# Grouped-query cross-attention with top-k masks, followed by two further attention layers

A Trainium2 kernel in raw Bass, and a series of changes to it. Each change is traced through the code, then its result is given.

`phase_a` runs 16 tiles of four batches each; every engine has its own instruction stream, with the first and last tile (on GpSimd only the first) unrolled around a hardware loop. The tensor engine fills PSUM banks with keys, values, queries and scores, the scalar engine copies the first three to SBUF and takes the exponentials of the scores, and the vector engine does the norms, row maxima, the top-20 selection and the residual sums. GpSimd fills constants and computes the reciprocal standard deviations, and the sync engine moves data between HBM and SBUF. Counting semaphores such as `kv_filled`, `kv_evac`, `s_filled` and `zero_done` order the engines, and helpers like `kv(t, n)` turn a position in the program into the fill number from which a wait's count is computed.

## The inputs

The reference program's inputs, by name, type and shape:

~~~text
x: float32 [64, 32, 512]
ctx_4096: float32 [64, 257, 512]
L0_xattn_Wq: float32 [1536, 512]
L0_xattn_Wk: float32 [384, 512]
L0_xattn_Wv: float32 [384, 512]
L0_xattn_Wo: float32 [512, 1536]
L0_attn_wq: float32 [512, 512]
L0_attn_wk: float32 [512, 128]
L0_attn_wv: float32 [512, 128]
L0_attn_wo: float32 [512, 512]
L0_ffn_weight: float32 [512, 512]
L0_ffn_bias: float32 [512]
L0_ffn_lora_A: float32 [3, 16, 512]
L0_ffn_lora_B: float32 [3, 512, 16]
L0_ffn_lora_start_indices: int32 [4]
L1_xattn_conv_w: float32 [1, 2, 7]
L1_xattn_bn_gamma: float32 [1]
L1_xattn_bn_beta: float32 [1]
L1_attn_w_qkv: float32 [768, 512]
L1_attn_b_qkv: float32 [768]
L1_attn_w_o: float32 [512, 256]
L1_attn_b_o: float32 [512]
L1_ffn_W: float32 [512, 512]
L1_ffn_mask: bool [512, 512]
~~~

## The kernel

This version passes the check below. Parts that the changes do not touch are left out, as marked.

~~~python
from contextlib import ExitStack
import numpy as np
import concourse.bass as bass
from concourse import mybir
F32 = mybir.dt.float32
I32 = mybir.dt.int32
U8 = mybir.dt.uint8
ALU = mybir.AluOpType
ACT = mybir.ActivationFunctionType
AX = mybir.AxisListType
P = 128
B, L, D = 64, 32, 512
CTX = 257
DC = D // P
TB = P // L
NT = B // TB
EPS = 1e-5
KVH, G, HD = 4, 4, 96
KW = KVH * HD
NKT = KW // P
S = CTX + L
TAIL = L + 1
XSCALE = 1.0 / float(np.sqrt(np.float32(HD)))
TOPK = 20
GONE = -3.0e38
K_ROWS = [(0, 0, 96), (1, 0, 32), (1, 32, 96), (2, 0, 64), (3, 0, 96), (2, 64, 96)]
PAIRS = [(0, 0, 0, 96), (1, 0, 96, 128), (1, 1, 0, 64), (2, 1, 64, 128), (2, 2, 96, 128), (3, 2, 0, 96)]
PAIRS_OF_HEAD = [[n for n, x in enumerate(PAIRS) if x[0] == g] for g in range(KVH)]
LANES = 4
AKVH, AG, AD = 8, 4, 16
AQ, AKV = AKVH * AG * AD, AKVH * AD
QKH = AKVH * (AG + 1)
ASCALE = 0.25
NLR, BIAS_ROW = 48, 64
L0_LOADS = 14
TAPS = 7
EH, EW = 8, 256
def wait(eng, sem, value):
    if not isinstance(value, int) or value > 0:
        eng.wait_ge(sem, value)
def build_program(nc, a, last_phase=9):
    ctx = ExitStack()
    with ctx:
        def sb(name, shape, dt=F32):
            return ctx.enter_context(nc.sbuf_tensor(name, shape, dt))
        def sem(name):
            return ctx.enter_context(nc.semaphore(name))
        X = sb("X", [P, NT * D])
        mask = sb("mask", [P, DC, B * L], U8)
# ... lines 50 to 58 left out
def dump(nc, a, X):
    with nc.semaphore("dump_out") as out_done, nc.Block() as block:
        @block.sync
        def _(sp):
            sp.dma_start(a["y"].rearrange("t p d -> p t d"), X[:].rearrange("p (t d) -> p t d", d=D)).then_inc(out_done, 16)
            sp.wait_ge(out_done, 16)
def phase_a(nc, a, X, mask, ident, neghalf, x_tile):
    ctx = ExitStack()
    with ctx:
        def sb(name, shape, dt=F32):
            return ctx.enter_context(nc.sbuf_tensor(name, shape, dt))
        def psum(name, shape):
            return ctx.enter_context(nc.psum_tensor(name, shape, F32))
        def sem(name):
            return ctx.enter_context(nc.semaphore(name))
        WqT = sb("WqT", [P, DC, NKT * G * P])
        WkT = sb("WkT", [P, DC, KW])
        WvT = sb("WvT", [P, DC, KW])
        WoT = sb("WoT", [P, NKT * G, D])
        clast = sb("clast", [P, DC, B])
        hid = sb("hid", [P, TB, DC, S])
        xn = sb("xn", [P, D])
        xnT = sb("xnT", [P, DC, P])
        QT = sb("QT", [P, len(PAIRS), TB, G * L])
        KT = sb("KT", [P, 2, NKT, S])
        V = sb("V", [P, 2, 2, KW])
        Vlat = sb("Vlat", [P, KW])
        Vtail = sb("Vtail", [TAIL, TB, KW])
        probs = sb("probs", [P, KVH, S])
        probsT = sb("probsT", [P, 2, 3, P])
        O = sb("O", [P, KW])
        OT = sb("OT", [P, NKT, G, TB, L])
        work = sb("work", [P, DC, CTX])
        top = [sb(f"top{k}", [P, DC, 8]) for k in range(3)]
        top_last = sb("top_last", [P, DC, 8])
        gate = sb("gate", [P, 1])
        rmax = sb("rmax", [P, KVH])
        nmax = sb("nmax", [P, KVH])
        rsum = sb("rsum", [P, 2, KVH])
        rinv = sb("rinv", [P, KVH])
        stats = sb("stats", [P, 6])
        mv = sb("mv", [P, 2])
        veps = sb("veps", [P, 1])
        rstd = sb("rstd", [P, 1])
        vlast_dram = nc.dram_tensor("vlast_dram", [B, KW], F32, kind="Internal").ap()
        psKV = psum("psKV", [P, 2, 512])
        psS = psum("psS", [P, 2, 512])
        psPT = psum("psPT", [P, 2, 512])
        psO = psum("psO", [P, 512])
# ... lines 108 to 115 left out
        ctx_in = [sem(f"ctx_in{j}") for j in range(TB)]
        zero_done = sem("zero_done")
        vlast_filled = sem("vlast_filled")
        vlast_evac = sem("vlast_evac")
        vlast_out = sem("vlast_out")
        vtail_in = sem("vtail_in")
        kv_filled = sem("kv_filled")
        kv_evac = sem("kv_evac")
        s_filled = sem("s_filled")
        rmax_done = sem("rmax_done")
# ... lines 126 to 139 left out
        def kv(t, n):
            if isinstance(t, int) and t == 0 and n < 5:
                return 1 + n
            if isinstance(t, int) and t == -1 and n > 20:
                return 6 + n - 21
            return 4 + 24 * t + n
        def kv_bank(t, n):
            return (kv(t, n) if isinstance(t, int) else n) % 2
        def m_ot(t, j):
# ... lines 149 to 153 left out
        def over_tiles(eng, body):
            body(0, True, False)
            with eng.Fori(1, NT - 1) as t:
                body(t, False, False)
            body(NT - 1, False, True)
        block = ctx.enter_context(nc.Block())
        @block.sync
        def _(sp):
            sp.dma_start(ident[:], a["ident"]).then_inc(const_in, 16)
            x_v = X[:].rearrange("p (t d) -> p t d", d=D)
            sp.dma_start(x_v[:, 0:1], a["x"][:, 0:1]).then_inc(x0_in, 16)
            sp.dma_start(clast[:], a["ctx_last"]).then_inc(const_in, 16)
            sp.dma_start(WvT[:], a["WvT"]).then_inc(wv_in, 16)
            sp.dma_start(WkT[:], a["WkT"]).then_inc(wk_in, 16)
            sp.dma_start(hid[:, 0, :, 0:CTX], a["ctxT"][0]).then_inc(ctx_in[0], 16)
            for c in range(DC):
                sp.dma_start(WqT[:, c], a["WqT"][:, c]).then_inc(wq_in, 16)
            for j in range(1, TB):
                sp.dma_start(hid[:, j, :, 0:CTX], a["ctxT"][j]).then_inc(ctx_in[j], 16)
            sp.dma_start(x_v[:, 1:NT], a["x"][:, 1:NT]).then_inc(x_in, 16)
            sp.dma_start(WoT[:], a["WoT"]).then_inc(wo_in, 16)
            sp.wait_ge(vlast_evac, 1)
            sp.dma_start(vlast_dram, O[0:B, :]).then_inc(vlast_out, 16)
            sp.wait_ge(vlast_out, 16)
            def load_tail(t):
                wait(sp, av_done, 16 * t)
                sp.dma_start(Vtail[0:1, :, :].rearrange("a j n -> a (j n)"),
                             vlast_dram[bass.ts(t, TB), :].rearrange("(a j) n -> a (j n)", a=1)).then_inc(vtail_in, 16)
                wait(sp, kv_evac, kv(t - 1, 20) + 1)
                for j in range(TB):
                    sp.dma_start(Vtail[1:TAIL, j, :], Vlat[L * j:L * j + L, :]).then_inc(vtail_in, 16)
            load_tail(0)
            def body(t, first, last):
                if last:
                    return
                for j in range(TB):
                    sp.wait_ge(kv_filled, kv(t, 5 * j + 4) + 1)
                    sp.wait_ge(topk_step, 8 * (TB * t + j) + 2)
                    sp.dma_start(hid[:, j, :, 0:CTX], a["ctxT"][TB * (t + 1) + j]).then_inc(ctx_in[j], 16)
                load_tail(t + 1)
            over_tiles(sp, body)
        @block.gpsimd
        def _(pool):
            pool.memset(neghalf[:], -0.5).then_inc(zero_done, 1)
            pool.memset(QT[:], 0.0).then_inc(zero_done, 1)
            pool.memset(top_last[:], GONE).then_inc(zero_done, 1)
            pool.wait_ge(zero_done, 3)
            def rstd_of(t):
                wait(pool, xn_ready, t)
                pool.wait_ge(veps_ready, t + 1)
                pool.tensor_tensor(rstd[:], veps[:], neghalf[:], ALU.pow).then_inc(rstd_ready, 1)
            rstd_of(0)
            with pool.Fori(1, NT) as t:
                rstd_of(t)
        @block.tensor
        def _(pe):
            def next_bank(t, n):
                wait(pe, kv_evac, kv(t, n) - 1)
                return psKV[:, kv_bank(t, n), :]
            def xt(t):
                pe.wait_ge(xn_ready, t + 1)
                wait(pe, m_evac, m_xt(t))
                for c in range(DC):
                    mm = pe.transpose(psM[:, P * c:P * c + P], xn[:, P * c:P * c + P], ident[:])
                mm.then_inc(m_filled, 1)
            def v_latents(t):
                out = next_bank(t - 1, 20)
                pe.wait_ge(m_evac, m_xt(t) + 1)
# ... lines 222 to 232 left out
            def k_part(t, j, k):
                out = next_bank(t, 5 * j + k)
                if k == 0:
                    pe.wait_ge(ctx_in[j], 16 * (t + 1))
                    pe.wait_ge(m_evac, m_xt(t) + 1)
                for c in range(DC):
                    mm = pe.matmul(out[:, 0:S], WkT[:, c, P * k:P * k + P], hid[:, j, c, :],
                                   start=(c == 0), stop=(c == DC - 1))
                mm.then_inc(kv_filled, 1)
            def v_part(t, j, s):
                out = next_bank(t, 5 * j + 3 + s)
                for c in range(DC):
                    mm = pe.matmul(out[:, 0:KW], hid[:, j, c, P * s:P * s + P], WvT[:, c, :],
                                   start=(c == 0), stop=(c == DC - 1))
                mm.then_inc(kv_filled, 1)
            def scores(t, j, h):
                b = TB * t + j
                wait(pe, exp_done, 4 * b + 2 * h)
                if h == 0:
                    pe.wait_ge(kv_evac, kv(t, 5 * j + 2) + 1)
                for g in (2 * h, 2 * h + 1):
                    ps = PAIRS_OF_HEAD[g]
                    for n, p in enumerate(ps):
                        mm = pe.matmul(psS[:, g % 2, 0:S], QT[:, p, j, :], KT[:, j % 2, PAIRS[p][1], :],
                                       start=(n == 0), stop=(n == len(ps) - 1))
                mm.then_inc(s_filled, 1)
            def turn_probs(t, j, g):
                at = 4 * (TB * t + j) + g
                pe.wait_ge(exp_done, at + 1)
                wait(pe, pt_evac, at - 1)
                for k, (lo, hi) in enumerate(((0, P), (P, 2 * P), (2 * P, S))):
                    mm = pe.transpose(psPT[0:hi - lo, g % 2, P * k:P * k + P], probs[:, g, lo:hi], ident[:])
                mm.then_inc(pt_filled, 1)
            def values(t, j, g):
                b = TB * t + j
                pe.wait_ge(pt_evac, 4 * b + g + 1)
                if g == 0:
                    pe.wait_ge(kv_evac, kv(t, 5 * j + 4) + 1)
                    pe.wait_ge(vtail_in, 80 * (t + 1))
                    wait(pe, o_evac, b)
                out = psO[:, HD * g:HD * g + HD]
                cols = slice(HD * g, HD * g + HD)
                pe.matmul(out, probsT[:, g % 2, 0, :], V[:, j % 2, 0, cols], start=True, stop=False)
                pe.matmul(out, probsT[:, g % 2, 1, :], V[:, j % 2, 1, cols], start=False, stop=False)
                pe.matmul(out, probsT[0:TAIL, g % 2, 2, :], Vtail[:, j, cols],
                          start=False, stop=True).then_inc(av_done, 1)
            def turn_out(t, j):
                pe.wait_ge(m_evac, m_ot(t, j))
                pe.wait_ge(o_evac, TB * t + j + 1)
                for k in range(NKT):
                    mm = pe.transpose(psM[:, P * k:P * k + P], O[:, P * k:P * k + P], ident[:])
                mm.then_inc(m_filled, 1)
            def project(t):
                pe.wait_ge(m_evac, m_proj(t))
                for n in range(NKT * G):
                    mm = pe.matmul(psM[:], OT[:, n // G, n % G].rearrange("p j q -> p (j q)"), WoT[:, n, :],
                                   start=(n == 0), stop=(n == NKT * G - 1))
                mm.then_inc(m_filled, 1)
            pe.wait_ge(const_in, 32)
            pe.wait_ge(wv_in, 16)
            for c in range(DC):
                mm = pe.matmul(psS[0:B, 0, 0:KW], clast[:, c, :], WvT[:, c, :], start=(c == 0), stop=(c == DC - 1))
            mm.then_inc(vlast_filled, 1)
            xt(0)
# ... lines 297 to 299 left out
            def body(t, first, last):
# ... lines 301 to 307 left out
                if first:
                    pe.wait_ge(wq_in, 64)
                    for k in range(NKT):
                        q(0, k)
                    pe.wait_ge(kv_evac, kv(-1, 23) + 1)
                else:
                    project(t - 1)
# ... lines 315 to 345 left out
                        values(t, j, 1)
                        if not last:
                            q(t + 1, 0)
                        turn_probs(t, j, 2)
                        turn_probs(t, j, 3)
                        if not last:
                            q(t + 1, 1)
                            q(t + 1, 2)
                    values(t, j, 2)
                    values(t, j, 3)
                if first:
                    pe.wait_ge(wo_in, 16)
            over_tiles(pe, body)
            turn_out(NT - 1, TB - 1)
            project(NT - 1)
        @block.scalar
        def _(act):
            def evac_k(t, j, k):
                act.wait_ge(kv_filled, kv(t, 5 * j + k) + 1)
                if k == 0:
                    wait(act, s_filled, 2 * (TB * t + j) - 2)
                act.activation(KT[:, j % 2, k, :], psKV[:, kv_bank(t, 5 * j + k), 0:S], ACT.Copy).then_inc(kv_evac, 1)
            def evac_v(t, j, s):
                act.wait_ge(kv_filled, kv(t, 5 * j + 3 + s) + 1)
                if s == 0:
                    wait(act, av_done, 4 * (TB * t + j) - 4)
                act.activation(V[:, j % 2, s, :], psKV[:, kv_bank(t, 5 * j + 3 + s), 0:KW], ACT.Copy).then_inc(kv_evac, 1)
            def evac_v_latents(t):
                wait(act, vtail_in, 80 * t)
                act.wait_ge(kv_filled, kv(t - 1, 20) + 1)
                act.activation(Vlat[:], psKV[:, kv_bank(t - 1, 20), 0:KW], ACT.Copy).then_inc(kv_evac, 1)
            def evac_q(t, k):
                wait(act, s_filled, 2 * TB * t)
                act.wait_ge(kv_filled, kv(t - 1, 21 + k) + 1)
                src = psKV[:, kv_bank(t - 1, 21 + k), :].rearrange("p (r j q) -> p r j q", r=G, j=TB)
                parts = [n for n, x in enumerate(PAIRS) if x[1] == k]
                for n in parts:
                    lo, hi = PAIRS[n][2:]
                    ins = act.activation(QT[lo:hi, n].rearrange("p j (r q) -> p r j q", r=G), src[lo:hi], ACT.Copy)
                ins.then_inc(kv_evac, 1)
            def exps(t, j, h):
                b = TB * t + j
                act.wait_ge(nmax_ready, 2 * b + h + 1)
                wait(act, pt_filled, 4 * b + 2 * h - 2)
                if h == 0:
                    wait(act, recip_done, b - 1)
                for g in (2 * h, 2 * h + 1):
                    act.activation(probs[:, g, :], psS[:, g % 2, 0:S], ACT.Exp, bias=nmax[:, g:g + 1],
                                   scale=XSCALE, accum_out=rsum[:, j % 2, g:g + 1]).then_inc(exp_done, 1)
            def evac_probs(t, j, g):
                at = 4 * (TB * t + j) + g
                act.wait_ge(pt_filled, at + 1)
                wait(act, av_done, at - 1)
                act.activation(probsT[:, g % 2, 0:2, :].rearrange("p a q -> p (a q)"), psPT[:, g % 2, 0:2 * P], ACT.Copy)
                act.activation(probsT[0:TAIL, g % 2, 2, :], psPT[0:TAIL, g % 2, 2 * P:3 * P],
                               ACT.Copy).then_inc(pt_evac, 1)
            act.wait_ge(vlast_filled, 1)
            act.activation(O[0:B, :], psS[0:B, 0, 0:KW], ACT.Copy).then_inc(vlast_evac, 1)
            evac_v_latents(0)
            def body(t, first, last):
                for k in range(NKT):
                    evac_k(t, 0, k)
                evac_v(t, 0, 0)
                evac_v(t, 0, 1)
                if first:
                    act.wait_ge(zero_done, 3)
                    for k in range(NKT):
                        evac_q(0, k)
                for j in range(TB):
                    exps(t, j, 0)
                    if j < TB - 1:
                        evac_k(t, j + 1, 0)
                        evac_k(t, j + 1, 1)
                    else:
                        evac_v(t, j, 1)
                    evac_probs(t, j, 0)
                    evac_probs(t, j, 1)
                    exps(t, j, 1)
                    if j < TB - 2:
                        evac_k(t, j + 1, 2)
                        evac_v(t, j + 1, 0)
                        evac_probs(t, j, 2)
                        evac_probs(t, j, 3)
                        evac_v(t, j + 1, 1)
                    elif j == TB - 2:
                        evac_k(t, j + 1, 2)
                        evac_probs(t, j, 2)
# ... lines 433 to 445 left out
        def _(dve):
            def norm_stats(t):
                wait(dve, xn_ready, t)
                dve.bn_stats(stats[:], x_tile(t)).then_inc(stats_done, 1)
                dve.wait_ge(stats_done, 2 * t + 1)
                wait(dve, rstd_ready, t)
                dve.memset(gate[:], 0.0)
                dve.bn_aggr(mv[:], stats[:]).then_inc(stats_done, 1)
                dve.wait_ge(stats_done, 2 * t + 2)
                dve.tensor_scalar(veps[:], mv[:, 1:2], EPS, None, ALU.add).then_inc(veps_ready, 1)
            def norm(t):
                dve.wait_ge(rstd_ready, t + 1)
                wait(dve, m_filled, m_xt(t - 1) + 1 if not (isinstance(t, int) and t == 0) else 0)
                dve.tensor_scalar(xn[:], x_tile(t), mv[:, 0:1], rstd[:, 0:1], ALU.subtract, ALU.mult)\
                   .then_inc(xn_ready, 1)
            def evac_xt(t):
                wait(dve, kv_filled, kv(t - 1, 20))
                dve.wait_ge(m_filled, m_xt(t) + 1)
                dve.tensor_copy(xnT[:].rearrange("p c q -> p (c q)"), psM[:])
                dve.tensor_copy(hid[:, :, :, CTX:S], psM[:].rearrange("p (c j q) -> p j c q", c=DC, j=TB))\
                   .then_inc(m_evac, 1)
            def row_max(t, j, h):
                b = TB * t + j
                dve.wait_ge(s_filled, 2 * b + h + 1)
                wait(dve, nmax_ready, 2 * b + h)
                dve.tensor_reduce(rmax[:, 2 * h:2 * h + 2], psS[:, :, 0:S], AX.X, ALU.max).then_inc(rmax_done, 1)
                dve.wait_ge(rmax_done, 2 * b + h + 1)
                wait(dve, exp_done, 4 * b + 2 * h - 2)
                dve.tensor_scalar(nmax[:, 2 * h:2 * h + 2], rmax[:, 2 * h:2 * h + 2], -XSCALE, None, ALU.mult)\
                   .then_inc(nmax_ready, 1)
            def evac_out(t, j):
# ... lines 477 to 482 left out
                wait(dve, m_filled, m_ot(t, j) if j else m_ot(t, 0) - 1)
                dve.tensor_tensor(O[:].rearrange("p (g d) -> p g d", g=KVH),
                                  psO[:, 0:KW].rearrange("p (g d) -> p g d", g=KVH),
                                  rinv[:].unsqueeze(2).to_broadcast([P, KVH, HD]), ALU.mult).then_inc(o_evac, 1)
            def evac_ot(t, j):
                dve.wait_ge(m_filled, m_ot(t, j) + 1)
                dve.tensor_copy(OT[:, :, :, j, :], psM[:, 0:KW].rearrange("p (k r q) -> p k r q", k=NKT, r=G))\
                   .then_inc(m_evac, 1)
            def add_projected(t):
                dve.wait_ge(m_filled, m_proj(t) + 1)
                dve.tensor_tensor(x_tile(t), x_tile(t), psM[:], ALU.add).then_inc(m_evac, 1)
            def topk(t, j, step):
                b = TB * t + j
                if step in (1, 2, 3, 4, 5, 7):
# ... lines 497 to 499 left out
                    dve.memset(gate[:], 0.0)
                src = hid[:, j, :, 0:CTX]
                if step in (1, 3, 5):
                    for c in range(DC):
                        ins = dve.max(top[step // 2][:, c, :], src[:, c, :] if step == 1 else work[:, c, :])
                elif step in (2, 4, 7):
                    picked = {2: top[0], 4: top[1], 7: top_last}[step]
                    for c in range(DC):
                        ins = dve.match_replace(work[:, c, :], picked[:, c, :],
                                                src[:, c, :] if step == 2 else work[:, c, :], GONE)
                elif step == 6:
                    dve.wait_ge(topk_step, 8 * b + 5)
                    ins = dve.tensor_copy(top_last[:, :, 0:4], top[2][:, :, 0:4])
                else:
                    dve.wait_ge(topk_step, 8 * b + 7)
                    ins = dve.tensor_scalar(mask[:, :, bass.ts(b, L)], work[:, :, 0:L], GONE, None, ALU.is_le)
                ins.then_inc(topk_step, 1)
            dve.wait_ge(x0_in, 16)
            norm_stats(0)
            norm(0)
            evac_xt(0)
            dve.wait_ge(zero_done, 3)
            dve.wait_ge(x_in, 16)
            dve.wait_ge(vlast_out, 16)
            def body(t, first, last):
                if not first:
                    evac_out(t - 1, TB - 1)
                    evac_ot(t - 1, TB - 1)
                    add_projected(t - 1)
                for j in range(TB):
                    if j:
                        evac_out(t, j - 1)
                    row_max(t, j, 0)
                    topk(t, j, 1)
                    if j:
                        evac_ot(t, j - 1)
                    if j == TB - 1 and not last:
                        evac_xt(t + 1)
                    topk(t, j, 2)
                    if j == 1 and not last:
                        norm_stats(t + 1)
                    if j == 2 and not last:
                        norm(t + 1)
                    row_max(t, j, 1)
                    for step in range(3, 9):
                        topk(t, j, step)
# ... lines 546 to 549 left out
def phase_rest(nc, a, X, mask, ident, neghalf, x_tile, last_phase):
    ctx = ExitStack()
    with ctx:
        def sb(name, shape, dt=F32):
            return ctx.enter_context(nc.sbuf_tensor(name, shape, dt))
        posT = sb("posT", [P, DC, NT * P])
        Y = sb("Y", [P, DC, 2, 2, B])
# ... lines 557 to 565 left out
        with nc.psum_tensor("psLane", [P, LANES, 1024], F32) as ps:
# ... lines 567 to 572 left out
def norm_sems(sem, name):
    return {k: sem(f"{name}_{k}") for k in ("stats", "aggr", "veps", "rstd", "xn", "xt", "xnT")}
def norm_stats(dve, n, t, u, x, small, gate, before):
    before()
    dve.memset(gate[:], 0.0)
    dve.bn_stats(small["stats"][:, u], x).then_inc(n["stats"], 1)
    dve.wait_ge(n["stats"], t + 1)
    dve.memset(gate[:], 0.0)
    dve.bn_aggr(small["mv"][:, u], small["stats"][:, u]).then_inc(n["aggr"], 1)
    dve.wait_ge(n["aggr"], t + 1)
    dve.tensor_scalar(small["veps"][:, u], small["mv"][:, u, 1:2], EPS, None, ALU.add).then_inc(n["veps"], 1)
# ... lines 584 to 623 left out
def layer0(nc, a, X, mask, ident, neghalf, x_tile, ps, bufs):
    posT, Y, lanes, xn, xnT, small, jmask, ones = bufs
    ctx = ExitStack()
    with ctx:
        def sb(name, shape, dt=F32):
            return ctx.enter_context(nc.sbuf_tensor(name, shape, dt))
        def sem(name):
            return ctx.enter_context(nc.semaphore(name))
# ... lines 632 to 647 left out
        QT = sb("lane_QT", [P, LANES, TB, P])
# ... lines 649 to 666 left out
        O = lambda u: xn[:, u]
        OT = lambda u: xnT[:, u]
# ... lines 669 to 674 left out
        def _(sp):
            n = 0
            for dst, name in ((w_qkv[:], "w_qkv0"), (cos[:], "cos"), (sin[:], "sin"), (causal[:], "causal"),
                              (block16[:], "block16"), (jmask[:], "jmask"), (w_o[:], "w_o0"), (w_ffn[:], "w_ffn0"),
                              (loraA[:], "loraA"), (batches[:], "batches"), (chosen[:], "chosen")):
                sp.dma_start(dst, a[name]).then_inc(w_in, 16)
                n += 1
            sp.dma_start(starts_i[:], a["starts"].rearrange("(o n) -> o n", o=1).to_broadcast([NLR, 4])).then_inc(w_in, 16)
            sp.dma_start(loraB[BIAS_ROW:BIAS_ROW + 1, :], a["ffn_bias"].rearrange("(o n) -> o n", o=1)).then_inc(w_in, 16)
            sp.wait_ge(zero_done, 1)
            sp.dma_start(loraB[0:NLR, :], a["loraB"]).then_inc(w_in, 16)
            assert n + 3 == L0_LOADS
        @block.gpsimd
        def _(pool):
            pool.memset(loraB[0:BIAS_ROW, :], 0.0).then_inc(zero_done, 1)
            pool.wait_ge(zero_done, 1)
            pool.memset(lora_t[0:BIAS_ROW], 0.0).then_inc(zero_done, 1)
            pool.wait_ge(zero_done, 2)
            pool.memset(lora_t[BIAS_ROW:BIAS_ROW + 1], 1.0).then_inc(zero_done, 1)
            pool.wait_ge(zero_done, 3)
            pool.memset(Vd[:], 0.0).then_inc(zero_done, 1)
            pool.wait_ge(zero_done, 4)
            pool.memset(ones[:], 1.0).then_inc(ones_done, 1)
            for j in range(TB):
                pool.wait_ge(ones_done, 1 + j)
                pool.memset(Vd[L * j:L * j + L, :, :, j, AD:AD + 1], 1.0).then_inc(ones_done, 1)
            pool.wait_ge(ones_done, 1 + TB)
            def rope_sum(t, u):
                pool.wait_ge(s["rope_terms"], t + 1)
                pool.tensor_tensor(roped(u), roped(u), terms(u), ALU.add).then_inc(s["roped"], 1)
            def shift(t, u):
                pool.wait_ge(s["max_done"], t + 1)
                v = sm(u).rearrange("p (n k) -> p n k", k=L)
                pool.tensor_tensor(v, v, small["rmax"][:, u].unsqueeze(2).to_broadcast([P, 32, L]), ALU.subtract)\
                    .then_inc(s["s_shifted"], 1)
            def rest_features(t, u):
                pool.wait_ge(s["crucial_ready"], t + 1)
                pool.tensor_tensor(rest(u).rearrange("p (c n) -> p c n", c=DC), posT[:, :, bass.ts(t, P)],
                                   crucial(u).rearrange("p (c n) -> p c n", c=DC), ALU.subtract)\
                    .then_inc(s["rest_ready"], 1)
            over_lanes(pool, SLOTS0, {
                "rstd1": lambda t, u: norm_rstd(pool, n1, t, u, small, neghalf), "rope_sum": rope_sum, "shift": shift,
                "rstd2": lambda t, u: norm_rstd(pool, n2, t, u, small, neghalf),
                "rstd3": lambda t, u: norm_rstd(pool, n3, t, u, small, neghalf), "rest": rest_features})
        @block.tensor
        def _(pe):
# ... lines 721 to 774 left out
            def lora_up(t, u):
                pe.wait_ge(s["lora_ready"], t + 1)
                pe.matmul(low(u), lora_t[:, u], loraB[:], start=False, stop=True).then_inc(s["ffn_filled"], 1)
            pe.wait_ge(w_in, 16 * L0_LOADS)
            pe.wait_ge(ones_done, 1 + TB)
# ... lines 780 to 786 left out
        def _(act):
            def evac_xnT(n):
                def stage(t, u):
                    act.wait_ge(n["xt"], t + 1)
                    act.activation(xnT[:, u].rearrange("p c q -> p (c q)"), high(u), ACT.Copy).then_inc(n["xnT"], 1)
                return stage
            def spread_v(t, u):
                act.wait_ge(s["rope_terms"], t + 1)
                for j in range(TB):
                    rows = slice(L * j, L * j + L)
                    ins = act.activation(Vd[rows, u, :, j, 0:AD],
                                         high(u)[rows, AKV:2 * AKV].rearrange("p (g d) -> p g d", g=AKVH), ACT.Copy)
                ins.then_inc(s["v_spread"], 1)
            def evac_q(t, u):
                act.wait_ge(s["qk_turned"], t + 1)
                act.activation(QT[:, u].rearrange("p j (r q) -> p r j q", r=AG),
                               low(u).rearrange("p (r j q) -> p r j q", r=AG, j=TB), ACT.Copy).then_inc(s["qt_ready"], 1)
            def exps(t, u):
                act.wait_ge(s["s_shifted"], t + 1)
# ... lines 806 to 808 left out
            def evac_pt(t, u):
                act.wait_ge(s["p_ready"], t + 1)
                act.wait_ge(s["pt_filled"], t + 1)
                act.activation(pT(u), ps[:, u, :], ACT.Copy).then_inc(s["pt_ready"], 1)
            def evac_ot(t, u):
                act.wait_ge(s["ot_filled"], t + 1)
                act.activation(OT(u).rearrange("p r (j q) -> p j r q", j=TB),
                               high(u).rearrange("p (j r q) -> p j r q", j=TB, r=AG), ACT.Copy).then_inc(s["ot_ready"], 1)
            def evac_pos(t, u):
                act.wait_ge(n3["xt"], t + 1)
# ... lines 819 to 824 left out
        def _(dve):
# ... lines 826 to 831 left out
            def rope(t, u):
# ... lines 833 to 840 left out
                for h in range(2):
                    ins = dve.tensor_tensor(dst[:, :, half * h:half * h + half], src[:, :, half * (1 - h):half * (2 - h)],
                                            sin[:, half * h:half * h + half].unsqueeze(1).to_broadcast([P, QKH, half]),
                                            ALU.mult)
                ins.then_inc(s["rope_terms"], 1)
            def spread_k(t, u):
                dve.wait_ge(s["qk_turned"], t + 1)
                for j in range(TB):
                    ins = dve.tensor_tensor(Kd(u)[:, j],
                                            high(u)[:, L * j:L * j + L].unsqueeze(1).to_broadcast([P, AKVH, L]),
                                            block16[:].unsqueeze(2).to_broadcast([P, AKVH, L]), ALU.mult)
                ins.then_inc(s["kd_ready"], 1)
            def mask_scores(t, u):
                dve.wait_ge(s["s_filled"], t + 1)
# ... lines 855 to 859 left out
            def normalise(t, u):
# ... lines 861 to 863 left out
                rinv = small["rinv"][:, u].rearrange("p (a g j) -> p a g j", a=2, g=4)
                dve.reciprocal(rinv, src[:, :, :, :, AD]).then_inc(s["rinv_ready"], 1)
                dve.wait_ge(s["rinv_ready"], t + 1)
                dst = O(u).rearrange("p (j a g d) -> p a g j d", j=TB, a=2, g=4)
                for h in range(2):
                    ins = dve.tensor_tensor(dst[:, h], src[:, h, :, :, 0:AD],
                                            rinv[:, h].unsqueeze(3).to_broadcast([P, 4, TB, AD]), ALU.mult)
                ins.then_inc(s["o_ready"], 1)
            def add_projected(t, u):
                dve.wait_ge(s["proj_filled"], t + 1)
# ... lines 874 to 888 left out
            def reduce_channels(t, u):
                dve.wait_ge(s["rest_ready"], t + 1)
                for which, part in ((0, crucial(u)), (1, rest(u))):
                    src = part.rearrange("p (c j n) -> p c j n", c=DC, j=TB)
                    for kind, op in ((0, ALU.max), (1, ALU.add)):
                        ins = dve.tensor_reduce(Y[:, :, kind, which, bass.ts(t, TB)], src, AX.X, op)
                ins.then_inc(s["reduced"], 1)
            dve.wait_ge(w_in, 16 * L0_LOADS)
            dve.tensor_copy(starts[:], starts_i[:]).then_inc(lora_step, 1)
# ... lines 898 to 905 left out
            dve.wait_ge(lora_step, 6)
            dve.wait_ge(zero_done, 4)
            def before1(t):
                wait(dve, n3["xt"], t - LANES + 1)
# ... lines 910 to 918 left out
def mix_gates(nc, a, neghalf, ps, Y, ones, blend):
    ctx = ExitStack()
    with ctx:
        def sb(name, shape, dt=F32):
            return ctx.enter_context(nc.sbuf_tensor(name, shape, dt))
        def sem(name):
            return ctx.enter_context(nc.semaphore(name))
# ... lines 926 to 929 left out
        Z = sb("Z", [P, DC, 2, B])
# ... lines 931 to 944 left out
        def _(sp):
            sp.dma_start(shifted[:], a["shifted"]).then_inc(c_in, 16)
            sp.dma_start(taps[:], a["taps"].rearrange("(o n) -> o n", o=1).to_broadcast([P, 2 * TAPS])).then_inc(c_in, 16)
            sp.dma_start(affine[:, 0:1], a["bn_gamma"].rearrange("(o n) -> o n", o=1).to_broadcast([P, 1])).then_inc(c_in, 16)
            sp.dma_start(affine[:, 1:2], a["bn_beta"].rearrange("(o n) -> o n", o=1).to_broadcast([P, 1])).then_inc(c_in, 16)
        @block.tensor
        def _(pe):
            pe.wait_ge(band_step, 2 * TAPS + 2)
            for o in range(DC):
                pairs = [(i, ch) for i in (o - 1, o, o + 1) if 0 <= i < DC for ch in range(2)]
                for n, (i, ch) in enumerate(pairs):
                    at = P * (o - i + 1)
                    mm = pe.matmul(conv[:, 2 * B * o:2 * B * (o + 1)], band[:, ch, at:at + P],
                                   Y[:, i, ch].rearrange("p w b -> p (w b)"), start=(n == 0), stop=(n == len(pairs) - 1))
            mm.then_inc(conv_done, 1)
            pe.wait_ge(step, 2)
            pe.matmul(sums, ones[:], part[:], start=True, stop=True).then_inc(sums_done, 1)
            pe.wait_ge(step, 6)
            pe.matmul(sums2, ones[:], part[:], start=True, stop=True).then_inc(sums_done, 1)
        @block.gpsimd
        def _(pool):
            pool.wait_ge(step, 7)
            for w in range(2):
                ins = pool.tensor_tensor(rstd[:, w:w + 1], moment[:, w:w + 1], neghalf[:], ALU.pow)
            ins.then_inc(pow_done, 1)
        @block.scalar
        def _(act):
            act.wait_ge(step, 9)
            act.activation(Z[:].rearrange("p c w b -> p (c w b)"), Z[:].rearrange("p c w b -> p (c w b)"),
                           ACT.Sigmoid).then_inc(sig_done, 1)
        @block.vector
        def _(dve):
# ... lines 977 to 982 left out
            for tap in range(TAPS):
                for ch in range(2):
# ... lines 985 to 988 left out
                    else:
                        dve.wait_ge(band_step, n - 1)
                        ins = dve.scalar_tensor_tensor(out=band[:, ch], in0=src, scalar=w, in1=band[:, ch],
                                                       op0=ALU.mult, op1=ALU.add)
                    ins.then_inc(band_step, 1)
                    n += 1
            dve.wait_ge(conv_done, 1)
# ... lines 996 to 1021 left out
def layer1(nc, a, X, mask, ident, neghalf, x_tile, ps, bufs, blend):
    posT, Y, lanes, xn, xnT, small, jmask, ones = bufs
    ctx = ExitStack()
    with ctx:
        def sb(name, shape, dt=F32):
            return ctx.enter_context(nc.sbuf_tensor(name, shape, dt))
        def sem(name):
            return ctx.enter_context(nc.semaphore(name))
# ... lines 1030 to 1037 left out
        QK = sb("lane_QK", [P, LANES, 4, P])
        V = sb("lane_V", [P, LANES, EW])
# ... lines 1040 to 1053 left out
        O = lambda u: xn[:, u, 0:EW]
        OT = lambda u: xnT[:, u, 0:EW // P]
# ... lines 1056 to 1060 left out
        def _(sp):
            row = lambda x, n: x.rearrange("(o n) -> o n", o=1).to_broadcast([P, n])
            sp.dma_start(w_ffn[:], a["w_ffn1"]).then_inc(w_in, 16)
            sp.dma_start(ffn_mask[:], a["ffn_mask"]).then_inc(w_in, 16)
            sp.dma_start(w_qkv[:], a["w_qkv1"]).then_inc(w_in, 16)
            sp.dma_start(w_o[:], a["w_o1"]).then_inc(w_in, 16)
            sp.dma_start(b_qk[:], a["b_qk1"]).then_inc(w_in, 16)
            sp.dma_start(b_v[:], row(a["b_v1"], EW)).then_inc(w_in, 16)
            sp.dma_start(b_o[:], row(a["b_o1"], D)).then_inc(w_in, 16)
            sp.dma_start(keep[:, 0], a["keep1"]).then_inc(w_in, 16)
            sp.dma_start(keep[:, 1], a["masked1"]).then_inc(w_in, 16)
            def store(t, u):
                sp.wait_ge(s["ffn_added"], t + 1)
                if isinstance(t, int):
                    sp.dma_start(a["y"][t], x_tile(t)).then_inc(out_done, 16)
                else:
                    sp.dma_start(a["y"][bass.ds(t, 1)].rearrange("a p d -> (a p) d"), x_tile(t)).then_inc(out_done, 16)
            over_lanes(sp, SLOTS1, {"store": store})
            sp.wait_ge(out_done, 16 * NT)
        @block.gpsimd
        def _(pool):
            pool.wait_ge(w_in, 16 * loads)
            def add_rest(t, u):
                pool.wait_ge(s["gated"], t + 1)
                v = mixed(u).rearrange("p (c j n) -> p c j n", c=DC, j=TB)
                for c in range(DC):
                    ins = pool.tensor_tensor(v[:, c], v[:, c],
                                             blend[:, c, 0, bass.ts(t, TB)].unsqueeze(2).to_broadcast([P, TB, L]), ALU.add)
                ins.then_inc(s["gate_added"], 1)
            def bias_rows(t, u):
                pool.wait_ge(n4["xn"], t + 1)
                pool.tensor_tensor(x_tile(t), x_tile(t), b_o[:], ALU.add).then_inc(s["bias_added"], 1)
            def spread_k(t, u):
                pool.wait_ge(s["qk_ready"], t + 1)
                for half in range(2):
                    for j in range(TB):
                        ins = pool.tensor_tensor(Kd(u)[:, half, j],
                                                 QK[:, u, 2 + half, L * j:L * j + L].unsqueeze(1).to_broadcast([P, 4, L]),
                                                 jmask[:].unsqueeze(2).to_broadcast([P, 4, L]), ALU.mult)
                ins.then_inc(s["kd_ready"], 1)
            def shift(t, u):
                pool.wait_ge(s["max_done"], t + 1)
                v = p[:, u].rearrange("p (h k) -> p h k", h=EH)
                pool.tensor_tensor(v, v, small["rmax"][:, u, 0:EH].unsqueeze(2).to_broadcast([P, EH, L]), ALU.subtract)\
                    .then_inc(s["s_shifted"], 1)
            over_lanes(pool, SLOTS1, {
                "add_rest": add_rest, "rstd1": lambda t, u: norm_rstd(pool, n4, t, u, small, neghalf),
                "bias": bias_rows, "spread_k": spread_k, "shift": shift,
                "rstd2": lambda t, u: norm_rstd(pool, n5, t, u, small, neghalf)})
# ... lines 1110 to 1167 left out
        def _(act):
            def evac_xnT(n):
                def stage(t, u):
                    act.wait_ge(n["xt"], t + 1)
                    wait(act, s["ffn_filled"], t - LANES + 1)
                    act.activation(xnT[:, u].rearrange("p c q -> p (c q)"), high(u), ACT.Copy).then_inc(n["xnT"], 1)
                return stage
            def evac_qk(t, u):
                act.wait_ge(s["qkv_filled"], t + 1)
                wait(act, s["kd_ready"], t - LANES + 1)
                for n in range(4):
                    ins = act.activation(QK[:, u, n], low(u)[:, P * n:P * n + P], ACT.Identity, bias=b_qk[:, n:n + 1])
                ins.then_inc(s["qk_ready"], 1)
            def exps(t, u):
                act.wait_ge(s["s_shifted"], t + 1)
                act.activation(p[:, u], p[:, u], ACT.Exp).then_inc(s["p_ready"], 1)
            def evac_pt(t, u):
                act.wait_ge(s["pt_filled"], t + 1)
                wait(act, s["av_filled"], t - LANES + 1)
                act.activation(pT(u), ps[:, u, :], ACT.Copy).then_inc(s["pt_ready"], 1)
            def evac_ot(t, u):
                act.wait_ge(s["ot_filled"], t + 1)
                act.activation(OT(u).rearrange("p n q -> p (n q)"), high(u)[:, 0:EW], ACT.Copy).then_inc(s["ot_ready"], 1)
            act.wait_ge(w_in, 16 * loads)
            over_lanes(act, SLOTS1, {"xnT1": evac_xnT(n4), "evac_qk": evac_qk, "exps": exps, "evac_pt": evac_pt,
                                     "evac_ot": evac_ot, "xnT2": evac_xnT(n5)})
        @block.vector
        def _(dve):
# ... lines 1196 to 1219 left out
            def evac_v(t, u):
                dve.wait_ge(s["qkv_filled"], t + 1)
                wait(dve, s["av_filled"], t - LANES + 1)
                dve.tensor_tensor(V[:, u], high(u)[:, 0:EW], b_v[:], ALU.add).then_inc(s["v_ready"], 1)
# ... lines 1224 to 1232 left out
            def spread_p(t, u):
# ... lines 1234 to 1236 left out
                for j in range(TB):
                    ins = dve.tensor_scalar(Pd(u)[:, :, j], v, jmask[:, j:j + 1], None, ALU.mult)
                ins.then_inc(s["pd_ready"], 1)
                dve.wait_ge(s["sum_done"], t + 1)
                dve.reciprocal(small["rinv"][:, u, 0:EH], small["rsum"][:, u]).then_inc(s["rinv_ready"], 1)
# ... lines 1242 to 1322 left out
def kernel(**inputs):
# ... lines 1324 to 1327 left out
    a = {k: nc.dram_tensor(f"in_{k}", v.shape, mybir.dt.from_np(v.dtype), kind="ExternalInput").ap()
         for k, v in arrays.items()}
    a["y"] = nc.dram_tensor("y", (NT, P, D), F32, kind="ExternalOutput").ap()
# ... lines 1331 to 1334 left out
~~~

## The check

Each version is built for the chip and then run in the instruction-level simulator with its race detector on. The run must end, and the outputs must be finite and agree with the reference within bounds. A version can fail by a data race (a PSUM bank conflict among them), a semaphore race, a deadlock, NaN or inf, wrong values, a read of memory that it has not written, or a refusal by the build. The simulator fills memory that was never written with NaN and refuses most reads of bytes that still belong to an earlier tile.

## Change 1, to the kernel above

~~~diff
--- before.py
+++ after.py
@@ -195,9 +195,8 @@
         @block.gpsimd
         def _(pool):
             pool.memset(neghalf[:], -0.5).then_inc(zero_done, 1)
-            pool.memset(QT[:], 0.0).then_inc(zero_done, 1)
             pool.memset(top_last[:], GONE).then_inc(zero_done, 1)
-            pool.wait_ge(zero_done, 3)
+            pool.wait_ge(zero_done, 2)
             def rstd_of(t):
                 wait(pool, xn_ready, t)
                 pool.wait_ge(veps_ready, t + 1)
~~~

The change deletes the `memset` that fills `QT` with zeros and lowers the GpSimd wait on `zero_done` from 3 to 2. Two things are to be checked: whether every element of `QT` that the matmuls in `scores` read has been written by then, and whether the increments of `zero_done` reach each value that the scalar and vector engines wait for.

`scores` reads `QT[:, p, j, :]` on all 128 partitions, while `evac_q` writes only rows `lo:hi` of each `PAIRS` entry. Entry `(0, 0, 0, 96)` leaves partitions 96 to 127 of its slot without a writer once the `memset` is gone, so `scores` would read memory that was never written. That fault is not met first, because `evac_q(0, k)` itself stands behind a wait on `zero_done`.

`zero_done` now gets one increment from the `neghalf` memset and one from the `top_last` memset, 2 in all; the rest of the GpSimd program increments only `rstd_ready`. GpSimd passes its wait for 2 and runs `rstd_of(0)`, so the vector engine gets through `norm(0)` and `evac_xt(0)` to `dve.wait_ge(zero_done, 3)` and stays there, in front of its first `body`.

The scalar engine cannot pass `act.wait_ge(zero_done, 3)`, which leaves `kv_evac` at 1 + 3 + 2 = 6, and the tensor engine needs `kv(-1, 23) - 1` = 7 in `q(0, 2)`. GpSimd's next step needs `veps_ready` at 2, from `norm_stats(t + 1)` behind the vector engine's wait. All four engines are stopped.

Verdict: it deadlocks.

Result: the version deadlocked.

~~~text
DeadlockException: Deadlock detected!
simulate(): machine quiescent with 41 timeline(s) still parked — deadlock:
  The program has branches, so an instruction said to be still to come may never run.
  Core 0: DVE is stuck at I-2212 (EventSemaphore, just before kernel.py:470):
~~~

## Change 2, to the kernel above

~~~diff
--- before.py
+++ after.py
@@ -23,9 +23,9 @@
 XSCALE = 1.0 / float(np.sqrt(np.float32(HD)))
 TOPK = 20
 GONE = -3.0e38
-K_ROWS = [(0, 0, 96), (1, 0, 32), (1, 32, 96), (2, 0, 64), (3, 0, 96), (2, 64, 96)]
-PAIRS = [(0, 0, 0, 96), (1, 0, 96, 128), (1, 1, 0, 64), (2, 1, 64, 128), (2, 2, 96, 128), (3, 2, 0, 96)]
-PAIRS_OF_HEAD = [[n for n, x in enumerate(PAIRS) if x[0] == g] for g in range(KVH)]
+K_ROWS = [(0, 0, 96), (1, 64, 96), (1, 0, 64), (2, 0, 64), (3, 0, 96), (2, 64, 96)]
+PARTS = [(0, 0, 0, 96, 0), (1, 0, 96, 128, 64), (1, 1, 0, 64, 0), (2, 1, 64, 128, 0), (3, 2, 0, 96, 0),
+         (2, 2, 96, 128, 64)]
 LANES = 4
 AKVH, AG, AD = 8, 4, 16
 AQ, AKV = AKVH * AG * AD, AKVH * AD
@@ -79,8 +79,8 @@
         hid = sb("hid", [P, TB, DC, S])
         xn = sb("xn", [P, D])
         xnT = sb("xnT", [P, DC, P])
-        QT = sb("QT", [P, len(PAIRS), TB, G * L])
-        KT = sb("KT", [P, 2, NKT, S])
+        QT = sb("QT", [HD, KVH, TB, G * L])
+        KT = sb("KT", [HD, 2, KVH, S])
         V = sb("V", [P, 2, 2, KW])
         Vlat = sb("Vlat", [P, KW])
         Vtail = sb("Vtail", [TAIL, TB, KW])
@@ -195,9 +195,8 @@
         @block.gpsimd
         def _(pool):
             pool.memset(neghalf[:], -0.5).then_inc(zero_done, 1)
-            pool.memset(QT[:], 0.0).then_inc(zero_done, 1)
             pool.memset(top_last[:], GONE).then_inc(zero_done, 1)
-            pool.wait_ge(zero_done, 3)
+            pool.wait_ge(zero_done, 2)
             def rstd_of(t):
                 wait(pool, xn_ready, t)
                 pool.wait_ge(veps_ready, t + 1)
@@ -251,10 +250,7 @@
                 if h == 0:
                     pe.wait_ge(kv_evac, kv(t, 5 * j + 2) + 1)
                 for g in (2 * h, 2 * h + 1):
-                    ps = PAIRS_OF_HEAD[g]
-                    for n, p in enumerate(ps):
-                        mm = pe.matmul(psS[:, g % 2, 0:S], QT[:, p, j, :], KT[:, j % 2, PAIRS[p][1], :],
-                                       start=(n == 0), stop=(n == len(ps) - 1))
+                    mm = pe.matmul(psS[:, g % 2, 0:S], QT[:, g, j, :], KT[:, j % 2, g, :], start=True, stop=True)
                 mm.then_inc(s_filled, 1)
             def turn_probs(t, j, g):
                 at = 4 * (TB * t + j) + g
@@ -364,7 +360,11 @@
                 act.wait_ge(kv_filled, kv(t, 5 * j + k) + 1)
                 if k == 0:
                     wait(act, s_filled, 2 * (TB * t + j) - 2)
-                act.activation(KT[:, j % 2, k, :], psKV[:, kv_bank(t, 5 * j + k), 0:S], ACT.Copy).then_inc(kv_evac, 1)
+                for g, tile, lo, hi, at in PARTS:
+                    if tile == k:
+                        ins = act.activation(KT[at:at + hi - lo, j % 2, g, :], psKV[lo:hi, kv_bank(t, 5 * j + k), 0:S],
+                                             ACT.Copy)
+                ins.then_inc(kv_evac, 1)
             def evac_v(t, j, s):
                 act.wait_ge(kv_filled, kv(t, 5 * j + 3 + s) + 1)
                 if s == 0:
@@ -378,10 +378,10 @@
                 wait(act, s_filled, 2 * TB * t)
                 act.wait_ge(kv_filled, kv(t - 1, 21 + k) + 1)
                 src = psKV[:, kv_bank(t - 1, 21 + k), :].rearrange("p (r j q) -> p r j q", r=G, j=TB)
-                parts = [n for n, x in enumerate(PAIRS) if x[1] == k]
-                for n in parts:
-                    lo, hi = PAIRS[n][2:]
-                    ins = act.activation(QT[lo:hi, n].rearrange("p j (r q) -> p r j q", r=G), src[lo:hi], ACT.Copy)
+                for g, tile, lo, hi, at in PARTS:
+                    if tile == k:
+                        ins = act.activation(QT[at:at + hi - lo, g].rearrange("p j (r q) -> p r j q", r=G), src[lo:hi],
+                                             ACT.Copy)
                 ins.then_inc(kv_evac, 1)
             def exps(t, j, h):
                 b = TB * t + j
@@ -408,7 +408,6 @@
                 evac_v(t, 0, 0)
                 evac_v(t, 0, 1)
                 if first:
-                    act.wait_ge(zero_done, 3)
                     for k in range(NKT):
                         evac_q(0, k)
                 for j in range(TB):
@@ -518,7 +517,7 @@
             norm_stats(0)
             norm(0)
             evac_xt(0)
-            dve.wait_ge(zero_done, 3)
+            dve.wait_ge(zero_done, 2)
             dve.wait_ge(x_in, 16)
             dve.wait_ge(vlast_out, 16)
             def body(t, first, last):
~~~

The change stores `QT` and `KT` per head on 96 partitions, copies them by a `PARTS` table, scores each head with one matmul, drops the `QT` memset with the scalar engine's wait, and lowers the other two waits on `zero_done` to 2. Two things are to be checked: whether `K_ROWS` and `PARTS` give each head's 96 channels matching partitions in `QT` and `KT`, and whether every remaining wait on `zero_done` matches its increments.

`K_ROWS` has lengths 96, 32, 64, 64, 96 and 32. Head 1's channels 64 to 95 are therefore rows 96 to 127 of tile 0, and its channels 0 to 63 are rows 0 to 63 of tile 1. `PARTS` sends these to partitions 64 and 0; head 2 is split likewise over tiles 1 and 2, and heads 0 and 3 go whole to partition 0. `evac_k` and `evac_q` use the same table, so channels match, and each head fills partitions 0 to 95 once. The matmul reads just those 96, so no zeros are needed.

Each key or query tile still gives one `kv_evac` increment, on its last copy; the Trainium skill's page "PSUM — Partial Sum Buffer" calls the ScalarE queue strict FIFO. `scores` waits for `kv(t, 5 * j + 2) + 1`, which covers all three key tiles, and the first tile's queries are covered by the wait for `kv(-1, 23) + 1` = 9. For a later `t`, `kv(t, 2)` is larger than `kv(t - 1, 23)`, so the wait in `scores` covers the queries too.

The `neghalf` and `top_last` memsets bring `zero_done` to 2. The remaining waits, on GpSimd and on the vector engine, both name 2, so both are met.

Verdict: it passes the check.

Result: the version passed the check.

## Change 3, to the kernel above

~~~diff
--- before.py
+++ after.py
@@ -408,7 +408,6 @@
                 evac_v(t, 0, 0)
                 evac_v(t, 0, 1)
                 if first:
-                    act.wait_ge(zero_done, 3)
                     for k in range(NKT):
                         evac_q(0, k)
                 for j in range(TB):
~~~

The change removes the scalar engine's wait on `zero_done` before the first tile's `evac_q` calls and keeps the GpSimd `memset` of `QT`. Two things are to be checked: whether the writes of `evac_q` to `QT` are ordered after that `memset` by some other chain of semaphores, and whether the matmuls in `scores` are ordered after the zeros they read in `QT`.

The three memsets raise `zero_done` to 3, and GpSimd passes `pool.wait_ge(zero_done, 3)` only when all have completed. Only then does `rstd_of(0)` increment `rstd_ready`. `norm(0)` on the vector engine waits for that 1 and gives `xn_ready`; `xt(0)` waits for it and gives `m_filled`; `evac_xt(0)` waits for that and gives `m_evac`. `k_part(0, 0, 0)` waits for `m_evac` before its matmuls, which are fill number `kv(0, 0)` = 1. `evac_q(0, 0)` waits for `kv_filled` at `kv(-1, 21) + 1` = 7, and matmuls complete in program order by the Trainium skill's page "TensorE: Matmul & The Clock Gate". So every write of `evac_q` comes after the `memset`.

`scores` for `j` = 0 waits for `kv_evac` at `kv(0, 2) + 1` = 4. Those increments come from scalar copies that waited for `kv_filled`, behind the same chain, so the zeros are in place. `evac_q` writes only rows `lo:hi`, which leaves the zeros elsewhere untouched for all 16 tiles. The vector engine's wait for 3 is met by the three memsets.

Verdict: it passes the check.

Result: the version passed the check.
